# A change to a kernel

A Trainium2 kernel in raw Bass. Each change is traced through the code before it is run; then its result is given, and at the end why.

## The inputs

From the reference program:

~~~python
kernel_name = 'mk_gnn_resnorm_d2_gnn_r8_7e2000'
~~~

The reference program's inputs, by name, type and shape:

~~~text
x: float32 [12500, 256]
src: int32 [200000]
dst: int32 [200000]
edge_attr_4: float32 [200000, 4]
edge_attr_8: float32 [200000, 8]
L0_gnn_W: float32 [256, 256]
L0_gnn_att_src: float32 [4, 64]
L0_gnn_att_dst: float32 [4, 64]
L0_gnn_bias: float32 [256]
L0_gnn_skip_W: float32 [256, 256]
L1_gnn_w1_s: float32 [64, 64]
L1_gnn_w1_v: float32 [64, 64]
L1_gnn_wsc_s: float32 [64, 64]
L1_gnn_wsc_v: float32 [64, 64]
L1_gnn_w2_s: float32 [128, 64]
L1_gnn_w2_v: float32 [128, 64]
L1_gnn_fc_w1: float32 [8, 64]
L1_gnn_fc_w2: float32 [64, 64]
L1_gnn_fc_w3: float32 [64, 256]
L1_gnn_g_s: float32 [64]
L1_gnn_g_v: float32 [64]
~~~

## The kernel

This version passes the check below. Parts that the changes do not touch are left out, as marked.

~~~python
from contextlib import ExitStack
import numpy as np
import concourse.bass as bass
from concourse import mybir
F32 = mybir.dt.float32
BF16 = mybir.dt.bfloat16
I32 = mybir.dt.int32
U16 = mybir.dt.uint16
ALU = mybir.AluOpType
ACT = mybir.ActivationFunctionType
AX = mybir.AxisListType
RMAX = bass.bass_isa.ReduceOp.max
ds = bass.ds
P = 128
NO_NODE = 1 << 20
GROUP = 4
PAIR = 2
CHUNK = 7
TURN = 4
def sizes(n_nodes, n_edges):
    nb = -(-n_nodes // (P * 2 * CHUNK)) * 2 * CHUNK
    ew = -(-n_edges // P)
    t = -(-(ew + nb - 1) // P) * P
    return nb, nb * P, ew, t
def wait(eng, s, value):
    if not (isinstance(value, int) and value <= 0):
        eng.wait_ge(s, value)
def wait_apart(eng, s, value):
    if not (isinstance(value, int) and value <= 0):
        eng.wait_ge(s, value)
        eng.nop(nofuse=True)
def landed(g, slot, dmas=1):
    return dmas * (16 // TURN * g + 16 - 16 // TURN * slot)
def steps(eng, n, lead, tail, step):
    first, last = 2 * TURN, (n - lead) // TURN * TURN
    for g in range(-lead, first):
        step(g, g % TURN, lambda v: 0 <= v < n)
    with eng.Fori(first // TURN, last // TURN) as i:
        for slot in range(TURN):
            step(i * TURN + slot, slot, lambda v: True)
    for g in range(last, n + tail):
        step(g, g % TURN, lambda v: 0 <= v < n)
def kernel_body(nc, x, xT, edges_sd, window_ends, ea8, ea4, W, WT, att_src, att_dst, bias, skip_W,
                                w1_s, w1_v, wsc_s, wsc_v, w2_s, w2_v, fc_w1, fc_w2, fc_w3, g_s, g_v, out,
                                n_nodes, n_edges):
    NB, NP, EW, T = sizes(n_nodes, n_edges)
    D = x.shape[1]
    H, C = att_src.shape
    MUL = w1_s.shape[0]
    NBAS = fc_w1.shape[0]
    HW = D + H
    WR = D + 4
    OR = D + 1
    NG, NU, NC = T // GROUP, T // PAIR, T // P
    NQ = -(-NC // 4)
    SLOPE, EPS = 0.2, 1e-5
    S8, S64 = float(1 / np.sqrt(float(NBAS))), float(1 / np.sqrt(float(MUL)))
    INV_SQRT3 = 0.5773502691896258
    assert NP <= 1 << 16 and D == 256 and H * C == D and MUL == C == 64 and NBAS == 8 and NB <= P and D == 4 * MUL
    def dram(name, shape, dt):
        return nc.dram_tensor(name, shape, dt).ap()
    h_tab = dram("h_tab", [NP, HW], F32)
    w_tab = dram("w_tab", [T * P, WR], F32)
    ot_tab = dram("ot_tab", [NG, P, GROUP * P], BF16)
    src_tab = dram("src_tab", [T, P], U16)
    x1_tab = dram("x1_tab", [NP, 2 * D], F32)
    ZERO = -(-(NP + P) // (NG * 32))
    part = [dram(f"part{k}", [NG * 32 * ZERO, OR], F32) for k in range(GROUP)]
    with ExitStack() as ctx:
        def sb(name, shape, dt=F32):
            return ctx.enter_context(nc.sbuf_tensor(name, shape, dt))
        def sem(name):
            return ctx.enter_context(nc.semaphore(name))
        def sems(prefix, names):
            return [sem(f"{prefix}_{n}") for n in names.split()]
        PS = ctx.enter_context(nc.psum_tensor("PS", [P, 8, 512], F32))
# ... lines 77 to 95 left out
        BIG = NB * 3 * D // 2
        big = sb("big", [P, BIG])
        ACC = BIG - NB * HW
        TABLES = 2 * EW + 2 * T + 4 * NC * P
        assert ACC * NB >= 0 and TABLES <= NB * HW and (3 * D // 2 - HW) * NB <= ACC
        acc = big[:, ACC:].rearrange("p (b d) -> p b d", d=HW)
        y3 = big[:, :].bitcast(BF16).rearrange("p (b i d) -> p b i d", i=3, d=D)
        tables = big[:, ACC:]
        ARENA = 10400
        arena = sb("arena", [P, ARENA])
        used = {}
        def cut_of(name, where, limit, n, at=None):
            at = used.get(name, 0) if at is None else at
            used[name] = at + n
            assert used[name] <= limit, (name, used[name], limit)
            return where[:, at:at + n]
        def cut(n, new_stage=False):
            return cut_of("arena", arena, ARENA, n, 0 if new_stage else None)
        def cut_b(n, new_stage=False):
            return cut_of("arena", arena, ARENA, n, B_KEPT if new_stage else None)
        def cut_a(n, new_stage=False):
            return cut_of("big", big, ACC, n, 0 if new_stage else None)
        ends = tables[0:NB, 0:2 * EW].rearrange("p (s w) -> p s w", s=2)
        iota_t = tables[:, 2 * EW:2 * EW + T]
        stepm = tables[0:NB, 2 * EW + T:2 * EW + 2 * T]
        at = 2 * EW + 2 * T
        sd_in = tables[:, at:at + 2 * NC * P].bitcast(I32).rearrange("p (c w e) -> p c w e", c=NC, w=2)
        sd_f = tables[:, at + 2 * NC * P:at + 4 * NC * P].rearrange("p (c w e) -> p c w e", c=NC, w=2)
        src_u = tables[:, at:at + NC * P // 2].bitcast(U16).rearrange("p (c e) -> p c e", c=NC)
        x_in = cut_a(4 * CHUNK * P, True).rearrange("p (s k n) -> p s k n", s=2, k=2)
        h_out = cut_a(2 * CHUNK * HW).rearrange("p (s k d) -> p s k d", s=2, k=CHUNK)
        bounds = cut_a(2)
        cnt = cut_a(8)
        two = cut_a(33)
        b128 = cut_a(NC)
        tile_col = cut_a(NC)
        wcol = cut_a(NC).bitcast(I32)
        skw = cut(2 * D, True).rearrange("p (k n) -> p k n", k=2)
        brow = cut(D)[0:1, :]
        wm = cut(4 * P).rearrange("p (k m u) -> p k m u", k=2, m=2)
        ones = cut(P)
        pself = cut(NB * H).rearrange("p (b h) -> p b h", h=H)
        rden = cut(NB * H).rearrange("p (b h) -> p b h", h=H)
        B_KEPT = used["arena"]
        iota_n = cut(P)
        zeros = cut(ZERO * OR)[0:32, :]
        fc1 = cut(P)[0:2 * NBAS, :]
        fc2 = cut(P)
        fc3 = cut(D)
        ac3 = cut(NB * 3 * H).bitcast(BF16).rearrange("p (b i h) -> p b i h", i=3, h=2 * H)
        dloc = cut(T // 2).bitcast(BF16)
        eat = cut(TURN * 2 * P).rearrange("p (s e) -> p s e", s=TURN)
        t1, t2, h1, h2 = (cut(2 * 2 * P).rearrange("p (s e) -> p s e", s=2) for _ in range(4))
        sh = cut(TURN * GROUP * 4).rearrange("p (s k d) -> p s k d", s=TURN, k=GROUP)
        upper = cut_a(P)
        Wx = cut_a(2 * (D + 2 * H)).rearrange("p (k n) -> p k n", k=2)
        WTs = cut_a(2 * D).rearrange("p (k n) -> p k n", k=2)
        att = cut_a(4 * H).rearrange("p (k n) -> p k n", k=2)
        logits = cut_a(NB * 3 * H).rearrange("p (b h) -> p b h", h=3 * H)
        lt = cut_a(NB * 2 * H).rearrange("p (b h) -> p b h", h=2 * H)
        m_buf = cut_a(HW + (H + 1) * P)
        m_row = m_buf[:, 0:HW]
        m_val = m_buf[:, HW:HW + H * P].rearrange("p (h e) -> p h e", h=H)
        m_out = m_buf[:, HW + H * P:HW + (H + 1) * P]
        m_idx = cut_a(1).bitcast(I32)
        m_dst = cut_a(1)
        m_red = cut_a(H)
        hg = cut_a(TURN * GROUP * HW, True).rearrange("p (s k d) -> p s k d", s=TURN, k=GROUP)
        oh = cut_a(TURN * GROUP * P).rearrange("p (s k n) -> p s k n", s=TURN, k=GROUP)
        ots = cut_a(TURN * GROUP * P // 2).bitcast(BF16).rearrange("p (s k e) -> p s k e", s=TURN, k=GROUP)
        wst = cut_a(TURN * GROUP * WR).rearrange("p (s k d) -> p s k d", s=TURN, k=GROUP)
        otp = PS[:, 0, 0:GROUP * P // 2].bitcast(BF16).rearrange("p (k e) -> p k e", k=GROUP)
        sidx = cut_a(TURN * GROUP).bitcast(I32).rearrange("p (s k) -> p s k", s=TURN)
        za = cut_a(2 * GROUP * H).rearrange("p (s k h) -> p s k h", s=2, k=GROUP)
        ad = cut_a(4 * GROUP * H).rearrange("p (s k h) -> p s k h", s=2, k=GROUP)
        zb = cut_a(2 * GROUP * H).rearrange("p (s k h) -> p s k h", s=2, k=GROUP)
        b_h = cut_b(TURN * D, True).rearrange("p (s d) -> p s d", s=TURN)
        b_x = cut_b(TURN * D).rearrange("p (s d) -> p s d", s=TURN)
        b_xT = cut_b(TURN * 2 * P).rearrange("p (s k n) -> p s k n", s=TURN, k=2)
        b_v = cut_b(TURN * D).rearrange("p (s d) -> p s d", s=TURN)
        b_e = cut_b(TURN * D).rearrange("p (s d) -> p s d", s=TURN)
# ... lines 177 to 180 left out
        mv = sb("mv", [P, TURN, 4])
        wt = cut(TURN * PAIR * WR, True).rearrange("p (s k d) -> p s k d", s=TURN, k=PAIR)
        c_ot = cut(2 * GROUP * P // 2).bitcast(BF16).rearrange("p (s k e) -> p s k e", s=2, k=GROUP)
        mid = cut(2 * PAIR * 6 * MUL).rearrange("p (s k c u) -> p s k c u", s=2, k=PAIR, c=6)
# ... lines 185 to 196 left out
        Y_BANK, T_BANK, O_BANK, OT_BANK, SUM_BANK = (0, 1), (2, 3), 4, (5, 6), 7
        oT = PS[:, 5:7, :].rearrange("p b n -> p (b n)")[:, P:6 * P].rearrange("p (j e) -> p j e", j=5)
        OT_S, OT_A, OT_D = 0, 1, (3, 2, 4)
# ... lines 200 to 202 left out
        c_num = sb("c_num", [P, TURN, PAIR, 2])
        d_p = cut(TURN * GROUP * OR, True).rearrange("p (s k d) -> p s k d", s=TURN, k=GROUP)
        d_x = cut(TURN * 2 * D).rearrange("p (s d) -> p s d", s=TURN)
        d_o = cut(TURN * D).rearrange("p (s d) -> p s d", s=TURN)
# ... lines 207 to 216 left out
        s_hps, s_hev, s_sdin, s_sdf, s_sdst, s_sdp, s_sdT, s_amax, s_gmax, s_lg, s_self, s_acc0, s_dl = sems(
            "s", "hps hev sdin sdf sdst sdp sdT amax gmax lg self acc0 dl")
        (s_idx, s_oh, s_otp, s_ots, s_ad, s_z, s_p, s_msg, s_agg, s_acc, s_f1, s_t1, s_h1, s_f2, s_t2, s_h2, s_f3,
         s_wev) = sems("a", "idx oh otp ots ad z p msg agg acc f1 t1 h1 f2 t2 h2 f3 wev")
        slots = "0 1 2 3"
        s_hg, s_otst, s_ea, s_sh, s_wst = (sems(f"a_{n}", slots) for n in ("hg", "otst", "ea", "sh", "wst"))
        (s_rden, s_bt, s_bsum, s_bskip, s_bv, s_bm, s_be, s_belu, s_bs, s_bmv, s_brstd, s_bx1, s_bxp, s_bxT, s_by,
         s_bout, s_br, s_bmid, s_blo) = sems(
# ... lines 225 to 234 left out
        TAB_WINDOWS, TAB_STEPS = 5, 8
        SD_PARTS = 2
        LG_PARTS, LG_SELF = 10, 13
        HUGE, RANGE = 1e30, 60.0
        IN_RANGE = "both rows are clamped to their range where they are built"
        N_W_ATT = 2 + 2 * H
        N_W = 2 + 8 + 3 + 2 * 6 + 4
        NCH = NB // CHUNK
        xv = xT.rearrange("(k p) n -> p k n", p=P)
        x1b = x1_tab.rearrange("(b p) d -> b p d", p=P)
        def one(v, i):
            return v[ds(i, 1)].rearrange("o p d -> (o p) d")
        def when_wide(eng):
            eng.wait_ge(s_flag, 1)
            return eng.If(eng.value_load(wide[:, :], min_val=0, max_val=1) > 0)
        def numbers(eng, row, at, n, below):
            return nc.values_load_multi_w_load_instructions(row[:, ds(at, n)], engines=(eng.engine,), min_val=0,
                                                            max_val=below - 1,
                                                            skip_runtime_bounds_check_because=IN_RANGE)[1]
        @block.sync
        def _(sp):
            loads = [0]
            def load(to, what, done=s_w):
                sp.dma_start(to, what).then_inc(done, 16)
                loads[0] += 1
# ... lines 260 to 268 left out
            def load_x(c, s, before):
                wait(sp, s_hps, before)
                sp.dma_start(x_in[:, s, :, :], xv[:, :, ds(c * (CHUNK * P), CHUNK * P)]).then_inc(s_xin[s], 16)
# ... lines 272 to 283 left out
            for i in range(2):
                load(fc1[i * NBAS:(i + 1) * NBAS, i * MUL:(i + 1) * MUL], fc_w1)
                load(fc2[i * MUL:(i + 1) * MUL, i * MUL:(i + 1) * MUL], fc_w2)
                for to, of in ((0, 0), (1, 2), (2, 1), (3, 3)):
# ... lines 288 to 300 left out
            def step_a(g, s, there):
                e = (s + 3) % TURN
                if there(g + 3):
                    wait(sp, s_f1, g)
                    sp.dma_start(eat[0:2 * NBAS, e, :], one(ea8, g + 3)).then_inc(s_ea[e], 16)
                if there(g):
                    for k in range(GROUP):
# ... lines 308 to 369 left out
            def step_d(b, s, there):
                if there(b + 4):
                    wait(sp, s_dsum, b + 1)
                    for k in range(GROUP):
                        sp.dma_start(d_p[:, s, k, :], one(pb[k], b + 4)).then_inc(s_din[s], 16)
                n = (s + 2) % TURN
                if there(b + 2):
                    wait(sp, s_dz, b - 1)
                    sp.dma_start(d_x[:, n, :], one(x1b, b + 2)).then_inc(s_dx[n], 16)
# ... lines 379 to 382 left out
        def _(pool):
            g = nc.gpsimd
            g.iota(iota_n[:, :], [[1, P]], base=0, channel_multiplier=0, allow_small_or_imprecise_dtypes=True)
            g.iota(part_no[:, :], [[0, 1]], base=0, channel_multiplier=1, allow_small_or_imprecise_dtypes=True)
            g.iota(trash[:, :], [[0, 1]], base=NP, channel_multiplier=1, allow_small_or_imprecise_dtypes=True)
            g.iota(bounds[:, :], [[P, 2]], base=0, channel_multiplier=P, allow_small_or_imprecise_dtypes=True)
            g.iota(tile_col[:, :], [[P, NC]], base=0, channel_multiplier=1, allow_small_or_imprecise_dtypes=True)
            g.iota(iota_t, [[1, T]], base=0, channel_multiplier=0, allow_small_or_imprecise_dtypes=True)
            g.iota(rank_i[:, :], [[0, 1]], base=187 << 23, channel_multiplier=-(1 << 23))
            g.memset(half[:, :], -0.5).then_inc(s_iota, 1)
            pool.wait_ge(s_win, 1)
            for c in range(NC):
                pool.indirect_dma_start(sd_in[:, c, :, :].rearrange("p w e -> p (w e)"), None, edges_sd,
                                        bass.IndirectOffsetOnAxis(ap=wcol[:, c:c + 1], axis=0)
                                        ).then_inc(s_sdin, 16)
            if NB * HW > TABLES:
                g.memset(tables[:, TABLES:], 0.0).then_inc(s_acc0, 1)
            hv = h_tab.rearrange("(c k p) d -> c p k d", k=CHUNK, p=P)
            def store_h(c, s):
                wait_apart(pool, s_hev, 2 * CHUNK * (c + 1))
                pool.dma_start(hv[ds(c, 1)].rearrange("o p k d -> (o p) k d"), h_out[:, s, :, :]
                               ).then_inc(s_hst[s], 16)
# ... lines 405 to 422 left out
            def step_a(g, s, there):
                if there(g):
                    wait_apart(pool, s_idx, g + 1)
                    for k in range(GROUP):
                        wait_apart(pool, s_agg, GROUP * (g - TURN) + k + 1)
                        pool.indirect_dma_start(hg[:, s, k, :], None, h_tab,
                                                bass.IndirectOffsetOnAxis(ap=sidx[:, s, k:k + 1], axis=0)
                                                ).then_inc(s_hg[s], 16)
# ... lines 431 to 450 left out
            def step_c(u, s, there):
                if there(u):
                    wait_apart(pool, s_cix, 2 * (u + 1))
                    for k in range(PAIR):
                        q = s % 2 * PAIR + k
                        wait_apart(pool, s_ccmb, u + 1)
                        wait_apart(pool, s_add[q], 8 * u - 8 * (s % 2))
                        pool.indirect_dma_start(part[q], bass.IndirectOffsetOnAxis(ap=c_idx[:, s, k:k + 1], axis=0),
                                                o_cmb[:, s, k, :], None, compute_op=ALU.add).then_inc(s_add[q], 16)
# ... lines 460 to 477 left out
        def _(act):
# ... lines 479 to 481 left out
            def evacuate_h(c, s, stored):
                wait_apart(act, s_hst[s], stored)
                for k in range(CHUNK):
                    wait_apart(act, s_hps, CHUNK * c + k + 1)
                    a.copy(h_out[:, s, k, :], PS[:, k, 0:HW]).then_inc(s_hev, 1)
                    a.copy(logits[:, ds(c * CHUNK + k, 1), 0:2 * H].rearrange("p o j -> p (o j)"),
                           PS[:, k, D:D + 2 * H]).then_inc(s_hev, 1)
            for c in range(2):
                evacuate_h(c, c, 0)
            with act.Fori(1, NCH // 2) as i:
                for s in range(2):
                    evacuate_h(i * 2 + s, s, i * 16)
            for q in range(NQ):
                n = min(4, NC - 4 * q) * P
                act.wait_ge(s_sdp, q + 1)
                a.copy(srcF[:, q * 4 * P:q * 4 * P + n], PS[:, q % 2, 0:n]).then_inc(s_sdT, 1)
            with when_wide(act):
                act.wait_ge(s_sdT, NQ)
                with act.Fori(0, T) as t:
                    wait_apart(act, s_mdone, t + 1)
                    a.copy(m_idx[:, :], srcF[:, ds(t, 1)])
                    a.copy(m_dst[:, :], dloc[:, ds(t, 1)]).then_inc(s_mcol, 1)
            act.wait_ge(s_lg, LG_SELF)
            a.activation(pself[:, :, :], lt[:, :, 0:H], ACT.Exp).then_inc(s_self, 1)
            act.wait_ge(s_sdT, NQ)
            def sources(g, s):
                a.copy(sidx[:, s, :], srcF[:, ds(g * GROUP, GROUP)]).then_inc(s_idx, 1)
            def step_a(g, s, there):
                n, m, o = (s + 1) % TURN, (s - 1) % TURN, (s - 3) % TURN
                def radial_weights(i):
                    wait(act, s_f3, 2 * (g - 3) + i + 1)
                    for k in (2 * i, 2 * i + 1):
                        a.mul(wst[:, o, k, 0:2 * MUL], PS[:, 4 + i, k % 2 * D:k % 2 * D + 2 * MUL],
                              sh[:, o, k, 0:1]).then_inc(s_wev, 1)
                    a.copy(wst[:, o, 2 * i:2 * i + 2, 2 * MUL:D],
                           PS[:, 4 + i, :].rearrange("p (k d) -> p k d", k=2)[:, :, 2 * MUL:D]).then_inc(s_wev, 1)
                if there(g - 3):
                    wait(act, s_wst[o], landed(g - 7, o) if there(g - 7) else 0)
                    wait(act, s_sh[o], landed(g - 3, o))
                    a.copy(wst[:, o, :, D:WR], sh[:, o, :, :])
                    radial_weights(0)
                if there(g - 1):
                    wait(act, s_z, 5 * g)
                    a.activation(hg[:, m, :, D:HW], za[:, m % 2, :, :], ACT.Exp).then_inc(s_p, 1)
                if there(g - 3):
                    radial_weights(1)
                if there(g + 3):
                    sources(g + 3, (s + 3) % TURN)
                if there(g - 1):
                    wait(act, s_f2, g)
                    wait(act, s_h2, g - 2)
                    a.activation(t2[:, m % 2, :], PS[:, 7, 0:2 * P], ACT.Tanh, scale=0.5).then_inc(s_t2, 1)
                if there(g + 1):
                    wait(act, s_f1, g + 2)
                    wait(act, s_h1, g)
                    a.activation(t1[:, n % 2, :], PS[:, 6, 0:2 * P], ACT.Tanh, scale=0.5).then_inc(s_t1, 1)
                if there(g + 1):
                    wait(act, s_otp, g + 2)
                    wait(act, s_otst[n], landed(g - 3, n) if there(g - 3) else 0)
                    wait(act, s_ad, g - 2)
                    a.copy(ots[:, n, :, :], otp).then_inc(s_ots, 1)
            steps(act, NG, 3, 3, step_a)
            def step_b(b, s, there):
                m, o, n = (s - 1) % TURN, (s - 2) % TURN, (s + 1) % TURN
                if there(b + 1):
                    wait(act, s_bv, b + 2)
                    wait(act, s_bs, b - 2)
                    a.activation(b_e[:, n, :], b_v[:, n, :], ACT.Relu, scale=-1.0).then_inc(s_bm, 1)
                if there(b + 1):
                    wait(act, s_bm, b + 2)
                    a.activation(b_e[:, n, :], b_e[:, n, :], ACT.Exp, scale=-1.0).then_inc(s_be, 1)
                if there(b - 2):
                    maps = PS[:, 3 + s % 2, :].rearrange("p (j m u) -> p j m u", j=2, m=2)
                    wait(act, s_by, b - 1)
                    a.copy(y3[:, ds(b - 2, 1), 0, :].rearrange("p o (j u) -> p (o j) u", j=2), maps[:, :, 0, :])
                    a.copy(b_x1[:, o, D:].rearrange("p (j u) -> p j u", j=2), maps[:, :, 1, :]).then_inc(s_bout, 1)
                if there(b - 1):
                    wait(act, s_bxp, b)
                    wait(act, s_by, b - 2)
                    a.copy(b_x1T[:, m % 2, :, :], PS[:, 2, 0:256].rearrange("p (k n) -> p k n", k=2)).then_inc(s_bxT, 1)
                if there(b - 2):
                    wait(act, s_br, b - 1)
                    a.copy(y3[:, ds(b - 2, 1), 1, :].rearrange("p o d -> p (o d)"), b_r[:, s % 2, :]).then_inc(s_bmid, 1)
            steps(act, NB, 1, 2, step_b)
            act.wait_ge(s_blo, NB)
            for s in range(TURN):
                act.wait_ge(s_bst[s], 16 * len(range(s, NB, TURN)))
            def step_c(u, s, there):
                o = (s - 3) % TURN
                def transposed(k):
                    wait(act, s_coT, u - 1)
                    wait(act, s_cmt, PAIR * (u - 1) + k + 1)
                    a.copy(midT[:, k, :, :], PS[:, T_BANK[k], 0:3 * P].rearrange("p (c e) -> p c e", c=3)
                           ).then_inc(s_cmT, 1)
# ... lines 576 to 601 left out
            def step_d(b, s, there):
                n = (s + 1) % TURN
                if there(b + 1):
                    wait(act, s_do, b + 2)
                    wait(act, s_dms, b - 2)
                    a.activation(d_q[:, n, 0:MUL], d_o[:, n, 0:MUL], ACT.Square, scale=float(1 / np.sqrt(MUL)),
                                 accum_out=d_n[:, n, 6:7])
                    a.activation(d_q[:, n, MUL:D], d_o[:, n, MUL:D], ACT.Square, scale=float(1 / np.sqrt(3 * MUL)),
                                 accum_out=d_n[:, n, 7:8]).then_inc(s_dsq, 1)
            steps(act, NB, 1, 0, step_d)
        @block.tensor
        def _(pe):
            mm = nc.tensor.matmul
            pe.wait_ge(s_const, 1)
            pe.wait_ge(s_tab, TAB_WINDOWS)
            mm(PS[0:NB, 7, 64:65], upper[0:NB, 0:NB], cnt[0:NB, 3:4], start=True, stop=True).then_inc(s_tabp, 1)
            pe.wait_ge(s_tab, TAB_STEPS)
            for c in range(NC):
                mm(PS[:, 7, 128 + 2 * c:130 + 2 * c], stepm[:, c * P:(c + 1) * P], two[0:NB, 0:33:32],
                   start=True, stop=True)
            for c in range(-(-T // 512)):
                e = min(T, (c + 1) * 512)
                last = mm(PS[0:33, c, 0:e - c * 512], two[0:NB, :], stepm[:, c * 512:e], start=True, stop=True)
            last.then_inc(s_tabp, 1)
            pe.wait_ge(s_watt_in, 16 * N_W_ATT)
            for k in range(2):
                for m in range(2):
                    last = mm(PS[:, 6, k * 2 * H:(k + 1) * 2 * H], WTs[:, m, k * P:(k + 1) * P], att[:, m, :],
                              start=(m == 0), stop=(m == 1))
            last.then_inc(s_watt, 1)
            pe.wait_ge(s_hwatt, 1)
            pe.wait_ge(s_win, 1)
            def node_maps(c, s, arrived):
                pe.wait_ge(s_xin[s], arrived)
                for k in range(CHUNK):
                    wait(pe, s_hev, 2 * (CHUNK * (c - 1) + k + 1))
                    for j in range(2):
                        last = mm(PS[:, k, 0:D + 2 * H], x_in[:, s, j, k * P:(k + 1) * P], Wx[:, j, :],
                                  start=(j == 0), stop=(j == 1))
                    last.then_inc(s_hps, 1)
# ... lines 642 to 653 left out
                    for c in range(4 * q, min(4 * q + 4, NC)):
                        last = nc.tensor.transpose(PS[:, 2 * w + q % 2, c % 4 * P:(c % 4 + 1) * P], z[:, c, :],
                                                   ident[:, :])
                last.then_inc(s_sdp, 1)
            pe.wait_ge(s_sdT, NQ)
            pe.wait_ge(s_dl, NQ)
            with when_wide(pe):
                with pe.Fori(0, T) as t:
                    pe.wait_ge(s_mcol, t + 1)
                    nc.tensor.transpose(PS[:, 1, 0:P], m_dst[:, 0:1].to_broadcast([P, P]), ident[:, :])
                    pe.wait_ge(s_mrow, t * 16 + 16)
                    for h in range(H):
                        last = nc.tensor.transpose(PS[:, 0, h * P:(h + 1) * P],
                                                   m_row[:, D + h:D + h + 1].to_broadcast([P, P]), ident[:, :])
                    last.then_inc(s_mps, 1)
            pe.wait_ge(s_scaled, 1)
            pe.wait_ge(s_lg, LG_PARTS)
            def step_a(g, s, there):
                n, m, p, o = (s + 1) % TURN, (s - 1) % TURN, (s - 2) % TURN, (s - 3) % TURN
                def third_layer():
                    wait(pe, s_h2, g - 2)
                    wait(pe, s_wev, 6 * (g - 3))
                    for k in range(2):
                        for i in range(2):
                            last = mm(PS[:, 4 + i, k * D:(k + 1) * D],
                                      h2[i * MUL:(i + 1) * MUL, o % 2, k * P:(k + 1) * P],
                                      fc3[i * MUL:(i + 1) * MUL, :], start=True, stop=True)
                            if k == 1:
                                last.then_inc(s_f3, 1)
                def sums(k):
                    t = GROUP * (g - 2) + k
                    wait(pe, s_msg, t + 1)
                    wait(pe, s_acc, t - 1)
                    mm(PS[:, 2 + k % 2, 0:HW], oh[:, p, k, :], hg[:, p, k, :], start=True, stop=True).then_inc(s_agg, 1)
                if there(g - 2):
                    sums(0)
                    sums(1)
                if there(g - 3):
                    third_layer()
                if there(g):
                    b = numbers(pe, block_row, g * GROUP, GROUP, NB)
                if there(g - 2):
                    sums(2)
                    sums(3)
                if there(g - 1):
                    wait(pe, s_h1, g)
                    wait(pe, s_h2, g - 1)
                    mm(PS[:, 7, 0:2 * P], fc2[:, :], h1[:, m % 2, :], start=True, stop=True).then_inc(s_f2, 1)
                if there(g + 1):
                    wait(pe, s_ea[n], landed(g + 1, n))
                    wait(pe, s_h1, g + 1)
                    mm(PS[:, 6, 0:2 * P], fc1[:, :], eat[0:2 * NBAS, n, :], start=True, stop=True).then_inc(s_f1, 1)
                if there(g):
                    wait(pe, s_ots, g + 1)
                    wait(pe, s_z, 5 * (g - 1) + 1)
                    for k in range(GROUP):
                        last = mm(PS[:, 1, k * 6 * H:(k + 1) * 6 * H], ots[:, s, k, :],
                                  ac3[:, ds(b[k], 1), :, :].rearrange("p o i j -> p (o i j)"), start=True, stop=True)
                    last.then_inc(s_ad, 1)
                if there(g + 1):
                    wait(pe, s_oh, g + 2)
                    wait(pe, s_ots, g + 1)
                    for k in range(GROUP):
                        last = nc.tensor.transpose(otp[:, k, :], oh[:, n, k, :].bitcast(BF16)[:, 1::2], ident_b[:, :])
                    last.then_inc(s_otp, 1)
            steps(pe, NG, 1, 3, step_a)
            pe.wait_ge(s_acc, GROUP * NG)
            pe.wait_ge(s_wev, 6 * NG)
            def step_b(b, s, there):
                m, n = (s - 1) % TURN, (s + 2) % TURN
                if there(b - 2):
                    wait(pe, s_bxT, b - 1)
                    wait(pe, s_bout, b - 3)
                    wait(pe, s_br, b - 3)
                    for j in range(2):
                        last = mm(PS[:, 3 + n % 2, j * D:(j + 1) * D], b_x1T[:, n % 2, j, :],
                                  wm[:, j, :, :].rearrange("p m u -> p (m u)"), start=True, stop=True)
                    last.then_inc(s_by, 1)
                if there(b + 2):
                    wait(pe, s_bin[n], landed(b + 2, n, 3))
                    wait(pe, s_bv, b + 1)
                    mm(PS[:, n % 2, 0:D], b_xT[:, n, 0, :], skw[:, 0, :], start=True, stop=False)
                    mm(PS[:, n % 2, 0:D], b_xT[:, n, 1, :], skw[:, 1, :], start=False, stop=False)
                    mm(PS[:, n % 2, 0:D], ones[0:1, :], brow[:, :], start=False, stop=True).then_inc(s_bskip, 1)
                if there(b - 1):
                    wait(pe, s_bx1, 2 * b)
# ... lines 740 to 745 left out
            def step_c(u, s, there):
                n, m, o = (s + 1) % TURN, (s - 1) % TURN, (s - 3) % TURN
                def transpose_mid(k):
                    wait(pe, s_cmid, u)
                    wait(pe, s_cmT, PAIR * (u - 2) + k + 1)
                    if k == 1:
                        wait(pe, s_cos, u - 2)
                    for j in range(3):
                        last = nc.tensor.transpose(PS[:, T_BANK[k], j * P:(j + 1) * P],
                                                   mid[:, m % 2, k, 2 * j:2 * j + 2, :].rearrange("p c u -> p (c u)"),
                                                   ident[:, :])
                    last.then_inc(s_cmt, 1)
                def sum_equal():
                    wait(pe, s_cos, u - 2)
                    wait(pe, s_cov, u - 2)
                    wait(pe, s_csame, u - 2)
                    wait(pe, s_ccmb, u - 3)
                    for k in range(PAIR):
                        last = mm(PS[:, SUM_BANK, k * D:(k + 1) * D], same[:, o, k, :], o_sb[:, k, :], start=True,
                                  stop=True)
                    last.then_inc(s_csum, 1)
                def count():
                    wait(pe, s_cnum, u - 3)
                    for k in range(PAIR):
                        eq = same[:, o, k, :].bitcast(BF16)[:, 1::2]
                        mm(counts[:, k, 0:1], eq, valid[:, ds((u - 3) * PAIR + k, 1)], start=True, stop=True)
                        last = mm(counts[:, k, 1:2], eq, rank_b[:, :], start=True, stop=True)
                    last.then_inc(s_ccnt, 1)
                if there(u - 2):
                    wait(pe, s_coTsb, u - 2)
                    wait(pe, s_cnum, u - 3)
                    for row, which, chunk, n_chunks, to in ((0, 0, 0, 1, OT_S), (0, 1, 1, 1, OT_A), (MUL, 1, 1, 2, OT_D[0]),
                                                            (0, 2, 2, 1, OT_D[1])):
                        rows_used = slice(row, P if which == 0 else row + MUL)
                        for k in range(PAIR):
                            if which == 0:
                                wait(pe, s_cmT, PAIR * (u - 1))
                            last = mm(oT[k * MUL:(k + 1) * MUL, to:to + n_chunks, :].rearrange("p j e -> p (j e)"),
                                      w2m[rows_used, which, :],
                                      midT[rows_used, k, chunk:chunk + n_chunks, :].rearrange("p c e -> p (c e)"),
                                      start=True, stop=True, tile_position=(row, k * MUL))
                    last.then_inc(s_coT, 1)
                if there(u + 1):
# ... lines 789 to 792 left out
                if there(u + 1):
# ... lines 794 to 796 left out
                    for k in range(PAIR):
                        for i in (2, 1, 0):
                            last = mm(PS[:, Y_BANK[n % 2], k * D:(k + 1) * D], c_ot[:, n // 2, n % 2 * PAIR + k, :],
                                      y3[:, ds(b[k], 1), i, :].rearrange("p o d -> p (o d)"),
                                      start=(i == 2), stop=(i == 0))
                    last.then_inc(s_cy, 1)
                if there(u - 3):
                    sum_equal()
                    wait(pe, s_coTsb, u - 1 if there(u - 2) else u - 2)
                    count()
                if there(u - 2):
                    wait(pe, s_coTsb, u - 1)
                    wait(pe, s_cmT, PAIR * u if there(u - 1) else PAIR * (u - 1))
                    nc.tensor.transpose(o_s, oT_sb[:, OT_S, :], ident[:, :])
                    wait(pe, s_cov, u - 2)
                    for j, of in enumerate((OT_A,) + OT_D):
                        last = nc.tensor.transpose(PS[:, O_BANK, j * P:(j + 1) * P], oT_sb[:, of, :], ident[:, :])
                    last.then_inc(s_co, 1)
            steps(pe, NU, 1, 3, step_c)
            pe.wait_ge(s_ccmb, NU)
            def step_d(b, s, there):
                n = (s + 3) % TURN
                if there(b + 3):
                    wait(pe, s_din[n], landed(b + 3, n, GROUP))
                    wait(pe, s_do, b)
                    for k in range(GROUP):
                        last = mm(PS[:, n, 0:OR], ident[:, :], d_p[:, n, k, :], start=(k == 0), stop=(k == GROUP - 1))
                    last.then_inc(s_dsum, 1)
            steps(pe, NB, 3, 0, step_d)
        @block.vector
        def _(dve):
            v = nc.vector
            v.memset(att[:, :, :], 0.0)
            v.memset(wm[:, :, :, :], 0.0)
            for tile in (zeros, fc2, two):
                v.memset(tile[:, :], 0.0)
            v.memset(ones[:, :], 1.0)
            v.memset(fc1[:, :], 0.0).then_inc(s_zeroed, 1)
            dve.wait_ge(s_iota, 1)
            v.tensor_scalar(ident[:, :], iota_n[:, :], part_no[:, 0:1], None, ALU.is_equal)
            v.tensor_scalar(ident_b[:, :], iota_n[:, :], part_no[:, 0:1], None, ALU.is_equal)
            v.tensor_copy(rank_b[:, :], rank)
            v.tensor_scalar(rank_top[:, :], rank, 2.5, None, ALU.mult)
            v.tensor_scalar(upper[:, :], iota_n[:, :], part_no[:, 0:1], None, ALU.is_gt).then_inc(s_const, 1)
            tab = [0]
            def link(ins):
                tab[0] += 1
                ins.then_inc(s_tab, 1)
                dve.wait_ge(s_tab, tab[0])
            dve.wait_ge(s_ends, 16)
            link(v.tensor_copy(ends, ends.bitcast(I32)))
            for col, which, bound in ((0, 1, 0), (1, 0, 1), (2, 1, 1)):
                link(v.tensor_scalar(stepm[:, 0:EW], ends[:, which, :], bounds[0:NB, bound:bound + 1], None,
                                     ALU.is_lt, ALU.add, accum_out=cnt[0:NB, col:col + 1]))
            link(v.tensor_scalar(cnt[0:NB, 3:4], cnt[0:NB, 1:2], cnt[0:NB, 0:1], 0.0, ALU.subtract, ALU.max))
            dve.wait_ge(s_tabp, 1)
            link(v.tensor_tensor(cnt[0:NB, 4:5], PS[0:NB, 7, 64:65], cnt[0:NB, 3:4], ALU.add))
            link(v.tensor_tensor(cnt[0:NB, 5:6], cnt[0:NB, 2:3], cnt[0:NB, 0:1], ALU.subtract))
            v.memset(two[:, 0:1], 1.0)
            v.tensor_tensor(two[0:NB, 32:33], cnt[0:NB, 5:6], cnt[0:NB, 3:4], ALU.subtract)
            link(v.tensor_scalar(stepm, iota_t[0:NB, :], cnt[0:NB, 4:5], None, ALU.is_ge))
            dve.wait_ge(s_tabp, 2)
            flat = PS[:, 0:4, :].rearrange("p b n -> p (b n)")[:, 0:T]
            v.tensor_scalar(block_row, flat[0:1, :], float(NB - 1), 0.0, ALU.min, ALU.max)
            link(v.tensor_tensor(iota_t[32:33, :], flat[32:33, :], iota_t[32:33, :], ALU.add))
            v.tensor_scalar(window_row, iota_t[32:33, :], float(EW - 1), 0.0, ALU.min, ALU.max)
            cols = PS[:, 7, 128:128 + 2 * NC].rearrange("p (c j) -> p c j", j=2)
            v.tensor_scalar(b128[:, :], cols[:, :, 0], float(P), None, ALU.mult)
            link(v.tensor_tensor(tile_col[:, :], cols[:, :, 1], tile_col[:, :], ALU.add))
            v.tensor_scalar(wcol[:, :], tile_col[:, :], float(EW - 1), None, ALU.min).then_inc(s_win, 1)
            dve.wait_ge(s_win, 1)
            v.memset(tables[:, 0:2 * EW + 2 * T], 0.0).then_inc(s_acc0, 1)
# ... lines 869 to 871 left out
            v.tensor_scalar(fc2[:, :], fc2[:, :], S64 / 2, None, ALU.mult)
            v.tensor_scalar(fc1[:, :], fc1[:, :], S8, None, ALU.mult)
            v.tensor_scalar(w2m[MUL:P, 0, :], w2m[MUL:P, 0, :], INV_SQRT3, None, ALU.mult).then_inc(s_scaled, 1)
            dve.wait_ge(s_sdin, 16 * NC)
# ... lines 876 to 885 left out
            def link_lg(ins):
                lg[0] += 1
                ins.then_inc(s_lg, 1)
                dve.wait_ge(s_lg, lg[0])
            def leaky(to, z):
                return v.scalar_tensor_tensor(to, z, SLOPE, z, ALU.mult, ALU.max)
# ... lines 892 to 927 left out
            link_lg(v.tensor_tensor(lt[:, :, :], logits[:, :, H:], ac3[:, :, 0, :], ALU.subtract))
            link_lg(v.tensor_copy(ac3[:, :, 1, :], lt[:, :, :]))
            link_lg(v.tensor_tensor(ac3[:, :, 2, :], lt[:, :, :], ac3[:, :, 1, :], ALU.subtract))
            assert lg[0] == LG_PARTS
            link_lg(v.tensor_tensor(lt[:, :, 0:H], a_src, logits[:, :, H:2 * H], ALU.add))
            link_lg(leaky(lt[:, :, 0:H], lt[:, :, 0:H]))
            link_lg(v.tensor_tensor(lt[:, :, 0:H], lt[:, :, 0:H], top, ALU.subtract))
            assert lg[0] == LG_SELF
            dve.wait_ge(s_dl, NQ)
            v.tensor_scalar(valid[:, :], dloc[:, :], 0.0, None, ALU.is_ge).then_inc(s_dl, 1)
            dve.wait_ge(s_dl, NQ + 1)
            v.scalar_tensor_tensor(valid[:, :], dloc[:, :], float(P), valid[:, :], ALU.is_lt, ALU.mult).then_inc(s_dl, 1)
            for s in range(2):
                dve.wait_ge(s_hst[s], 16 * (NCH // 2))
            dve.wait_ge(s_acc0, 4 if NB * HW > TABLES else 3)
            def step_a(g, s, there):
                n, m, o = (s + 2) % TURN, (s - 1) % TURN, (s - 2) % TURN
                def half_silu(to, t, z):
                    return v.scalar_tensor_tensor(to, t, 1.0, z, ALU.add, ALU.mult)
                def message(k):
                    x = hg[:, o, k, 0:D].rearrange("p (h c) -> p h c", h=H)
                    v.tensor_tensor(x, x, hg[:, o, k, D:HW].rearrange("p (h o) -> p h o", o=1).to_broadcast([P, H, C]),
                                    ALU.mult).then_inc(s_msg, 1)
                def add_up(k):
                    t = GROUP * (g - 2) + k
                    wait(dve, s_agg, t + 1)
                    wait(dve, s_acc, t)
                    x = acc[:, ds(b[k], 1), :].rearrange("p o d -> p (o d)")
                    v.tensor_tensor(x, x, PS[:, 2 + k % 2, 0:HW], ALU.add).then_inc(s_acc, 1)
                if there(g - 2):
                    wait(dve, s_p, g - 1)
                    message(0)
                    message(1)
                    message(2)
                    b = numbers(dve, block_row, (g - 2) * GROUP, GROUP, NB)
                if there(g - 1):
                    wait(dve, s_ad, g)
                    v.tensor_reduce(ad[:, m % 2, :, :],
                                    PS[:, 1, 0:GROUP * 6 * H].rearrange("p (k i j) -> p k j i", k=GROUP, i=3),
                                    AX.X, ALU.add).then_inc(s_z, 1)
                if there(g):
                    wait(dve, s_t1, g + 1)
                    wait(dve, s_f2, g - 1)
                    half_silu(h1[:, s % 2, :], t1[:, s % 2, :], PS[:, 6, 0:2 * P]).then_inc(s_h1, 1)
                if there(g - 1):
                    wait(dve, s_hg[m], landed(g - 1, m, GROUP))
                    wait(dve, s_z, 5 * g - 4)
                    v.tensor_tensor(za[:, m % 2, :, :], hg[:, m, :, D:HW], ad[:, m % 2, :, 0:H], ALU.add).then_inc(s_z, 1)
                if there(g - 2):
                    add_up(0)
                if there(g - 1):
                    wait(dve, s_z, 5 * g - 3)
                    leaky(zb[:, m % 2, :, :], za[:, m % 2, :, :]).then_inc(s_z, 1)
                if there(g - 2):
                    message(3)
                if there(g - 1):
                    wait(dve, s_z, 5 * g - 2)
                    v.tensor_tensor(za[:, m % 2, :, :], zb[:, m % 2, :, :], ad[:, m % 2, :, H:], ALU.subtract
                                    ).then_inc(s_z, 1)
                if there(g - 2):
                    add_up(1)
                    wait(dve, s_t2, g - 1)
                    wait(dve, s_f3, 2 * (g - 3))
                    half_silu(h2[:, o % 2, :], t2[:, o % 2, :], PS[:, 7, 0:2 * P]).then_inc(s_h2, 1)
                    add_up(2)
                if there(g - 1):
                    wait(dve, s_z, 5 * g - 1)
                    v.tensor_scalar(za[:, m % 2, :, :], za[:, m % 2, :, :], 0.0, None, ALU.min).then_inc(s_z, 1)
                if there(g - 2):
                    add_up(3)
                if there(g + 2):
                    wait(dve, s_agg, GROUP * (g - 1))
                    v.tensor_tensor(oh[:, n, :, :],
                                    iota_n[:, :].rearrange("p (o n) -> p o n", o=1).to_broadcast([P, GROUP, P]),
                                    dloc[:, ds((g + 2) * GROUP, GROUP)].rearrange("p (k o) -> p k o", o=1
                                                                                  ).to_broadcast([P, GROUP, P]),
                                    ALU.is_equal).then_inc(s_oh, 1)
            steps(dve, NG, 2, 2, step_a)
            dve.wait_ge(s_acc, T)
            dve.wait_ge(s_self, 1)
            v.tensor_tensor(rden[:, :, :], acc[:, :, D:HW], pself[:, :, :], ALU.add).then_inc(s_rden, 1)
            dve.wait_ge(s_rden, 1)
            v.reciprocal(rden[:, :, :], rden[:, :, :]).then_inc(s_rden, 1)
            dve.wait_ge(s_rden, 2)
            def mean_and_variance(s, b, done):
                wait_apart(dve, done, 3 * b + 1)
                v.bn_aggr(mv[:, s, 0:2], stat[:, s, :]).then_inc(done, 1)
            def variance_plus_eps(s, b, done):
                wait(dve, done, 3 * b + 2)
                v.tensor_scalar(mv[:, s, 2:3], mv[:, s, 1:2], EPS, None, ALU.add).then_inc(done, 1)
            def normalized(to, of, s):
                return v.tensor_scalar(to, of, mv[:, s, 0:1], mv[:, s, 3:4], ALU.subtract, ALU.mult)
            def step_b(b, s, there):
                n, m = (s + 1) % TURN, (s - 1) % TURN
                if there(b + 1):
                    hs4 = b_h[:, n, :].rearrange("p (h c) -> p h c", h=H)
                    wait_apart(dve, s_bt, 2 * (b + 2))
                    v.tensor_tensor(hs4, hs4, rden[:, ds(b + 1, 1), :].rearrange("p o (h c) -> p (o h) c", c=1
                                                                                 ).to_broadcast([P, H, C]),
                                    ALU.mult).then_inc(s_bsum, 1)
                if there(b):
                    wait(dve, s_be, b + 1)
                    v.scalar_tensor_tensor(b_e[:, s, :], b_e[:, s, :], -1.0, b_x[:, s, :], ALU.add, ALU.add
# ... lines 1031 to 1072 left out
                    def spread(z):
                        return z.rearrange("p k (o u) -> p k o u", o=1).to_broadcast([P, PAIR, 3, MUL])
# ... lines 1075 to 1159 left out
_WEIGHTS = ["bias", "skip_W", "w1_s", "w1_v", "wsc_s", "wsc_v", "w2_s", "w2_v", "fc_w1", "fc_w2", "fc_w3", "g_s", "g_v"]
def kernel(**inputs):
# ... lines 1162 to 1192 left out
    aps = {k: nc.dram_tensor(f"in_{k}", v.shape, mybir.dt.from_np(v.dtype), kind="ExternalInput").ap()
           for k, v in arrays.items()}
    out = nc.dram_tensor("out", [np_, x.shape[1]], F32, kind="ExternalOutput").ap()
# ... lines 1196 to 1199 left out
~~~

## The check

Each version is built for the chip and then run in the instruction-level simulator with its race detector on. The run must end, and the outputs must be finite and agree with the reference within bounds. A version can fail by a data race, a semaphore race, a deadlock, NaN or inf, wrong values, a read of memory that it has not written, or a refusal by the build. The simulator fills memory that was never written with NaN and refuses most reads of bytes that still belong to an earlier tile.

## Change 1, to the kernel above

~~~diff
--- before.py
+++ after.py
@@ -139,7 +139,7 @@
         B_KEPT = used["arena"]
         iota_n = cut(P)
         zeros = cut(ZERO * OR)[0:32, :]
-        fc1 = cut(P)[0:2 * NBAS, :]
+        fc1 = cut(P)
         fc2 = cut(P)
         fc3 = cut(D)
         ac3 = cut(NB * 3 * H).bitcast(BF16).rearrange("p (b i h) -> p b i h", i=3, h=2 * H)
@@ -520,10 +520,6 @@
                     wait(act, s_sh[o], landed(g - 3, o))
                     a.copy(wst[:, o, :, D:WR], sh[:, o, :, :])
                     radial_weights(0)
-                if there(g - 1):
-                    wait(act, s_z, 5 * g)
-                    a.activation(hg[:, m, :, D:HW], za[:, m % 2, :, :], ACT.Exp).then_inc(s_p, 1)
-                if there(g - 3):
                     radial_weights(1)
                 if there(g + 3):
                     sources(g + 3, (s + 3) % TURN)
@@ -535,6 +531,9 @@
                     wait(act, s_f1, g + 2)
                     wait(act, s_h1, g)
                     a.activation(t1[:, n % 2, :], PS[:, 6, 0:2 * P], ACT.Tanh, scale=0.5).then_inc(s_t1, 1)
+                if there(g - 1):
+                    wait(act, s_z, 5 * g)
+                    a.activation(hg[:, m, :, D:HW], za[:, m % 2, :, :], ACT.Exp).then_inc(s_p, 1)
                 if there(g + 1):
                     wait(act, s_otp, g + 2)
                     wait(act, s_otst[n], landed(g - 3, n) if there(g - 3) else 0)
@@ -685,24 +684,24 @@
                     wait(pe, s_msg, t + 1)
                     wait(pe, s_acc, t - 1)
                     mm(PS[:, 2 + k % 2, 0:HW], oh[:, p, k, :], hg[:, p, k, :], start=True, stop=True).then_inc(s_agg, 1)
+                if there(g - 3):
+                    third_layer()
                 if there(g - 2):
                     sums(0)
                     sums(1)
-                if there(g - 3):
-                    third_layer()
                 if there(g):
                     b = numbers(pe, block_row, g * GROUP, GROUP, NB)
-                if there(g - 2):
-                    sums(2)
-                    sums(3)
                 if there(g - 1):
                     wait(pe, s_h1, g)
                     wait(pe, s_h2, g - 1)
                     mm(PS[:, 7, 0:2 * P], fc2[:, :], h1[:, m % 2, :], start=True, stop=True).then_inc(s_f2, 1)
+                if there(g - 2):
+                    sums(2)
+                    sums(3)
                 if there(g + 1):
                     wait(pe, s_ea[n], landed(g + 1, n))
                     wait(pe, s_h1, g + 1)
-                    mm(PS[:, 6, 0:2 * P], fc1[:, :], eat[0:2 * NBAS, n, :], start=True, stop=True).then_inc(s_f1, 1)
+                    mm(PS[:, 6, 0:2 * P], fc1[:, :], eat[:, n, :], start=True, stop=True).then_inc(s_f1, 1)
                 if there(g):
                     wait(pe, s_ots, g + 1)
                     wait(pe, s_z, 5 * (g - 1) + 1)
@@ -831,6 +830,7 @@
             for tile in (zeros, fc2, two):
                 v.memset(tile[:, :], 0.0)
             v.memset(ones[:, :], 1.0)
+            v.memset(eat[:, :, :], 0.0)
             v.memset(fc1[:, :], 0.0).then_inc(s_zeroed, 1)
             dve.wait_ge(s_iota, 1)
             v.tensor_scalar(ident[:, :], iota_n[:, :], part_no[:, 0:1], None, ALU.is_equal)
@@ -959,40 +959,41 @@
                     message(0)
                     message(1)
                     message(2)
+                    message(3)
                     b = numbers(dve, block_row, (g - 2) * GROUP, GROUP, NB)
                 if there(g - 1):
                     wait(dve, s_ad, g)
                     v.tensor_reduce(ad[:, m % 2, :, :],
                                     PS[:, 1, 0:GROUP * 6 * H].rearrange("p (k i j) -> p k j i", k=GROUP, i=3),
                                     AX.X, ALU.add).then_inc(s_z, 1)
-                if there(g):
-                    wait(dve, s_t1, g + 1)
-                    wait(dve, s_f2, g - 1)
-                    half_silu(h1[:, s % 2, :], t1[:, s % 2, :], PS[:, 6, 0:2 * P]).then_inc(s_h1, 1)
+                if there(g - 2):
+                    add_up(0)
                 if there(g - 1):
                     wait(dve, s_hg[m], landed(g - 1, m, GROUP))
                     wait(dve, s_z, 5 * g - 4)
                     v.tensor_tensor(za[:, m % 2, :, :], hg[:, m, :, D:HW], ad[:, m % 2, :, 0:H], ALU.add).then_inc(s_z, 1)
                 if there(g - 2):
-                    add_up(0)
+                    add_up(1)
                 if there(g - 1):
                     wait(dve, s_z, 5 * g - 3)
                     leaky(zb[:, m % 2, :, :], za[:, m % 2, :, :]).then_inc(s_z, 1)
                 if there(g - 2):
-                    message(3)
+                    wait(dve, s_t2, g - 1)
+                    wait(dve, s_f3, 2 * (g - 3))
+                    half_silu(h2[:, o % 2, :], t2[:, o % 2, :], PS[:, 7, 0:2 * P]).then_inc(s_h2, 1)
                 if there(g - 1):
                     wait(dve, s_z, 5 * g - 2)
                     v.tensor_tensor(za[:, m % 2, :, :], zb[:, m % 2, :, :], ad[:, m % 2, :, H:], ALU.subtract
                                     ).then_inc(s_z, 1)
                 if there(g - 2):
-                    add_up(1)
-                    wait(dve, s_t2, g - 1)
-                    wait(dve, s_f3, 2 * (g - 3))
-                    half_silu(h2[:, o % 2, :], t2[:, o % 2, :], PS[:, 7, 0:2 * P]).then_inc(s_h2, 1)
                     add_up(2)
                 if there(g - 1):
                     wait(dve, s_z, 5 * g - 1)
                     v.tensor_scalar(za[:, m % 2, :, :], za[:, m % 2, :, :], 0.0, None, ALU.min).then_inc(s_z, 1)
+                if there(g):
+                    wait(dve, s_t1, g + 1)
+                    wait(dve, s_f2, g - 1)
+                    half_silu(h1[:, s % 2, :], t1[:, s % 2, :], PS[:, 6, 0:2 * P]).then_inc(s_h1, 1)
                 if there(g - 2):
                     add_up(3)
                 if there(g + 2):
~~~

### Trace

1. The diff, in order.
- `fc1` becomes all 128 rows of its arena cut (same columns).
- ACT: `radial_weights(1)` directly follows `radial_weights(0)`; the Exp (`s_z`, `s_p`) moves behind both Tanh.
- PE: `third_layer()` (banks 4, 5) goes before `sums(0)`; f2 (bank 7) before `sums(2)`; f1 (bank 6) contracts over 128 rows of `fc1` and `eat`.
- DVE: memset of all `eat`; `message(3)` joins 0 to 2; the add_ups spread; h2 before the subtract; h1 after the min.

2. Who writes rows 16 to 127 of both f1 operands? `v.memset(eat[:, :, :], 0.0)` and the widened fc1 memset, both on DVE. DMAs fill only rows 0:16, and `v.tensor_scalar(fc1[:, :], ..., S8...)` multiplies zeros by a finite number. PE waits `s_scaled` 1, incremented by a later DVE instruction behind many DVE semaphore waits. The extra terms are 0*0. No NaN.

3. Can an `eat` load overtake the memset? The load waits only `s_f1`. The `s_zeroed` increment is on the fc1 memset after it; the Trainium skill calls the DVE queue strict FIFO. Sync's wait on `s_zeroed` is in omitted lines; the fc1 and fc2 loads need that same wait, and precede `step_a` on the sync stream. The printed lines show no failure. `eat` is a live arena cut not sharing columns with another first-stage cut.

4. Is f1 legal? Stationary [128,128], moving [128,256], output 256 fp32 in bank 6, 1 KiB. Arena use is unchanged. Stage B overlays `fc1` and `eat` with full-partition buffers (`b_h` at `B_KEPT` onward), so rows 0:16 already need the ordering the new rows need; those load waits are left out.

5. Does early f2 close a cycle? At PE step g, f2(g-1) waits `s_h2` g-1, i.e. h2(g-2), in DVE step g. Before h2 DVE needs only add_up(0), add_up(1), whose sums PE issues before f2. add_up(2) comes after h2. At g=10: PE sums t=32, 33; DVE adds both; h2(8) raises `s_h2` to 9; f2(9) passes; sums t=34 needs `s_acc` 33. No cycle.

6. Does late h1 block PE? f1(g+1) waits `s_h1` g+1, h1(g) in DVE step g. DVE first needs add_up(2) (PE sums(2), ahead of f1), t1(g) from ACT step g-1, f2(g-2) from PE step g-1. add_up(3) needs sums(3), also ahead of f1. sums(3) needs `s_acc` t-1, add_up(1). Closed.

7. Does the Exp behind t1 close one? ACT step g: t1(g+1) needs f1(g+1), hence h1(g). DVE step g before h1(g) needs p(g-2), t2(g-2), t1(g), all ACT step g-1. p(g-1) is first needed in DVE step g+1. ots(g+1) needs otp(g+1), last in PE step g, with oh(g+1) from DVE step g-1.

8. third_layer(g-3): `s_h2` g-2 is h2(g-3), DVE step g-1; `s_wev` 6(g-3) is ACT step g-1. ACT step g then waits `s_f3` 2(g-3)+1 and +2, from PE's first work of step g. h2(g-2) waits `s_f3` 2(g-3): third layer g-4, the last reader of its slot.

9. Bank reuse. Bank 7: f2(g-1) waits h2(g-2), which waited t2(g-2); both readers are done. Bank 6: f1(g+1) waits h1(g), which waited t1(g). Bank 1: ad(g) waits `s_z` 5g-4, reduce(g-1). Banks 2, 3: sums t waits `s_acc` t-1, add_up t-2.

10. SBUF reuse. t1 slot: `s_h1` g covers h1(g-1). t2: `s_h2` g-2 covers h2(g-3). h1: `s_f2` g-1 covers f2(g-2). `za` of g-1 replaces g-3, whose Exp is covered by `s_p` g-1. Exp waits `s_z` 5g, so the logits in `hg` have been read. `message(3)` reads weights written by one activation covering all four k, under the same `s_p`; the gather was awaited at DVE step g-1.

11. `s_z` keeps the order reduce, za, leaky, subtract, min at 5g-4 to 5g; `s_acc` and `s_msg` keep k order. add_up(k) waits `s_acc` t, so equal blocks are ordered.

12. Ends. PE g=-1: f1(0) waits nothing on h1; t1(0) at ACT -1; h1(0) at DVE 0; f1(1) follows. g=1: f2(0) waits `s_h1` 1. g=NG: f2(NG-1) waits h2(NG-2), DVE step NG. NG+1: h2(NG-1) needs t2 at ACT NG. NG+2: third_layer(NG-1) needs `s_h2` NG. All meet.

13. No fault appears. The riskiest access is f1's read of `eat` rows 16 to 127, closed by the memset ahead of `s_scaled`; the riskiest order is f2 before sums(2), closed by h2 preceding `add_up(2)`. The remaining doubt is the omitted sync waits. A pass is forecast.

Verdict before the run: it passes the check (chance of passing: 88 in 100).

### Result

The version failed with a data race.

~~~text
RaceCondition: Single-core race (core 0)
WRITE(big) without proper synchronization with prior op READ(big) that updates a_hg_0 to 16, but this WRITE only waited on a_hg_0 >= 0.
Prior Instruction I-1377 :  PL DMACopy out=[dt.float32@big_set:[[37632, 128], [1, 260]]] in=[dt.float32@h_tab_set:[[260, 12544], [1, 260]], dt.int32@big_set+11392:[[37632, 128], [1, 1]], R[Pool_last_index_1375]] queue=qPoolDynamic mode=Copy oob_is_err=True cce_op=AluOpType.bypass single_packet=False ant_dge_precooked=False  update:S[a_hg_0]+=16
Current Instruction I-2652 : ACT TensorCopy out=[dt.int32@big_set+11392:[[37632, 128], [1, 4]]] in=[dt.float32@srcF_set+16:[[1664, 128], [1, 4]]]  update:S[a_idx]++1
~~~

## Trying a fix

The message pairs a Pool gather, I-1377, which reads `sidx` and raises `a_hg_0` to 16, with ACT copy I-2652, which writes `sidx` having waited only for 0. The copy's source offset 16 is `g * GROUP` for tile 4, so it is `sources(4)` at ACT step 1; it reuses slot 0, whose indices the gathers of tile 0 read. In general `sources(g + 3)` replaces tile g-1. Before the change, the Exp's `s_z` wait for 5g stood ahead: it follows `za`, which waited for all four gathers. Moving the Exp behind both Tanh removed that cover. `s_f3` and the Pool's `s_idx` wait do not supply it. A repair must await all four gathers before the copy; a direct `s_hg[m]` wait keeps the new Exp place. No other printed ACT write needed the old cover.

~~~diff
--- before.py
+++ after.py
@@ -523,4 +523,5 @@
                     radial_weights(1)
                 if there(g + 3):
+                    wait(act, s_hg[m], landed(g - 1, m, GROUP) if there(g - 1) else 0)
                     sources(g + 3, (s + 3) % TURN)
                 if there(g - 1):
~~~

For tile 0 the wait is for 64, all four gathers; in the loop the same formula serves DVE. The next gathers on that semaphore wait for the `s_idx` increment behind this copy, so none races with the wait. Gathers of tile g-1 need indices and sums from earlier steps, so no cycle appears in printed lines. One more ACT register expression is a small risk. Left-out Sync and Pool waits could still hide a second fault from the reordering. Chance of passing: 85 in 100.

The patched version passed the check.

The pass confirms that the `s_hg[m]` wait closes the reported race and that no second fault shows in the simulator; the patched version was not run on a chip. It cures the fault and keeps every move of the change. It gives up one overlap: ACT holds at `sources`, with both Tanh queued behind, until the gathers of tile g-1 have landed. A wait on `s_z` for 5g-3 there, the count of `za`, would also cover them.

## Why change 1 failed

The deciding rule is the check's own: a write that replaces indices must be ordered after the DMA that reads them. Before the change that order came through DVE, by the `s_z` wait ahead of the Exp. On a chip, engines are ordered only by semaphores, as the Trainium skill's architecture page says. A late Pool could therefore gather with group 4's indices (not run).

The trace in hindsight. Step 10 is the faulty one. It listed the SBUF slots `t1`, `t2`, `h1`, `za` and `hg`, but never `sidx`, the one tile ACT writes without a wait of its own between the Exp's old and new places (the writes of `wst`, `t2` and `t1` there have waits). Step 7 examined the Exp's move only for a cycle: it asked what the Exp and its neighbours wait for, not what the Exp's wait had been protecting. Step 1 did note that the Exp "moves behind both Tanh", but did not say that this also passes `sources`.

The printed code was enough to find it: `sources` takes no wait, and (g+3) % 4 equals (g-1) % 4. Steps 5, 6 and 9, on the early f2, the late h1 and the banks, hold, and the patched version passes with those moves in place. Step 13 ranked f1 and f2 as riskiest and missed the wait that had been protecting another engine's gather.

To carry over. When an instruction moves later together with its wait, list every access and semaphore increment between its old and new places on that queue. For each, find which remaining wait still covers what the moved wait ordered before it. Here that is the write of the index slot, and the last reader is a gather issued by another engine. A wait of the instruction's own counts only if it covers that reader.
